# A change to a kernel

A Trainium2 kernel in Tile for eight cores. Each change is traced through the code before it is run; then its result is given, and at the end why.

## The inputs

From the reference program:

~~~python
kernel_name = 'mk_seq_preln_d1_jaxref_r8_22c363'
~~~

The reference program's inputs, by name, type and shape, before any split over the cores:

~~~text
L0_attn_tokens: bfloat16 [32, 256, 128]
L0_attn_norm_w: bfloat16 [128]
L0_attn_Wq: bfloat16 [128, 1024]
L0_attn_Wkv: bfloat16 [128, 2048]
L0_attn_Wo: bfloat16 [1024, 128]
L0_attn_q_gamma: bfloat16 [16, 64]
L0_attn_k_gamma: bfloat16 [16, 64]
L0_ffn_w1: bfloat16 [512, 128]
L0_ffn_b1: bfloat16 [512]
L0_ffn_w2: bfloat16 [128, 512]
L0_ffn_b2: bfloat16 [128]
~~~

## The kernel

This version passes the check below.

~~~python
from concourse import mybir
import concourse.bass as bass
from concourse.masks import make_identity
AF = mybir.ActivationFunctionType
ALU = mybir.AluOpType
AX = mybir.AxisListType
BF = mybir.dt.bfloat16
F16 = mybir.dt.float16
F32 = mybir.dt.float32
I32 = mybir.dt.int32
NB = 4
H = 16
DH = 64
SCL = 64.0 / 50.0
CAP = 50.0 / 8.0
EPS_LN = 1e-5
EPS_RMS = 1.1920929e-07
def input_shard_spec():
    return {"L0_attn_tokens": (("core_a", "core_b", "hbm"), None, None)}
def newton_rsqrt(nc, pool, y, x, shape, iters=2, tag="nr"):
    s = pool.tile(shape, I32, name=tag + "_s")
    t = pool.tile(shape, F32, name=tag + "_t")
    cur = pool.tile(shape, F32, name=tag + "_y")
    nc.vector.tensor_scalar(s[:], x.bitcast(I32), 1, None, op0=ALU.logical_shift_right)
    nc.vector.tensor_scalar(cur[:].bitcast(I32), s[:], -1.0, float(0x5F3759DF), op0=ALU.mult, op1=ALU.add)
    for k in range(iters):
        nc.vector.scalar_tensor_tensor(t[:], x, -0.5, cur[:], op0=ALU.mult, op1=ALU.mult)
        nc.vector.tensor_tensor(t[:], t[:], cur[:], op=ALU.mult)
        dst = y if k == iters - 1 else cur[:]
        nc.vector.scalar_tensor_tensor(dst, t[:], 1.5, cur[:], op0=ALU.add, op1=ALU.mult)
def kernel(tc, ins, outs):
    nc = tc.nc
    tokens = ins["L0_attn_tokens"]
    out = outs[0]
    from contextlib import ExitStack
    with ExitStack() as es:
        cst = es.enter_context(tc.tile_pool(name="cst", bufs=1))
        wk = es.enter_context(tc.tile_pool(name="wk", bufs=2))
        pp = es.enter_context(tc.tile_pool(name="pp", bufs=2))
        ps_s = es.enter_context(tc.tile_pool(name="ps_s", bufs=2, space=bass.MemoryType.PSUM))
        ps_o = es.enter_context(tc.tile_pool(name="ps_o", bufs=1, space=bass.MemoryType.PSUM))
        ps_m = es.enter_context(tc.tile_pool(name="ps_m", bufs=2, space=bass.MemoryType.PSUM))
        x = cst.tile([128, NB, 2, 128], BF, name="x")
        for b in range(NB):
            nc.sync.dma_start(out=x[:, b], in_=tokens[b].rearrange("(p t) d -> p t d", t=2))
        wq = cst.tile([128, 1024], BF, name="wq")
        wkv = cst.tile([128, 2048], BF, name="wkv")
        nc.scalar.dma_start(out=wq[:], in_=ins["L0_attn_Wq"][:, :])
        nc.scalar.dma_start(out=wkv[:], in_=ins["L0_attn_Wkv"][:, :])
        nw = cst.tile([128, 1], BF, name="nw")
        nc.sync.dma_start(out=nw[:], in_=ins["L0_attn_norm_w"][:].rearrange("(p f) -> p f", f=1))
        gall = cst.tile([32, 64], BF, name="gall")
        nc.sync.dma_start(out=gall[0:16, :], in_=ins["L0_attn_q_gamma"][:, :])
        nc.sync.dma_start(out=gall[16:32, :], in_=ins["L0_attn_k_gamma"][:, :])
        wo = cst.tile([128, 8, 128], BF, name="wo")
        nc.sync.dma_start(out=wo[:], in_=ins["L0_attn_Wo"][:, :].rearrange("(c p) d -> p c d", p=128))
        w1 = cst.tile([128, 4, 128], BF, name="w1")
        nc.sync.dma_start(out=w1[:], in_=ins["L0_ffn_w1"][:, :].rearrange("(c p) d -> p c d", p=128))
        w2 = cst.tile([128, 512], BF, name="w2")
        nc.sync.dma_start(out=w2[:], in_=ins["L0_ffn_w2"][:, :])
        b1 = cst.tile([128, 4], BF, name="b1")
        nc.sync.dma_start(out=b1[:], in_=ins["L0_ffn_b1"][:].rearrange("(c p) -> p c", p=128))
        b2 = cst.tile([1, 128], BF, name="b2")
        nc.sync.dma_start(out=b2[:], in_=ins["L0_ffn_b2"][:].rearrange("(f p) -> f p", f=1))
        ident = cst.tile([128, 128], BF, name="ident")
        make_identity(nc, ident[:])
        ones2 = cst.tile([128, 2], BF, name="ones2")
        nc.gpsimd.memset(ones2[:], 0.0)
        nc.gpsimd.memset(ones2[0:64, 0:1], 1.0)
        nc.gpsimd.memset(ones2[64:128, 1:2], 1.0)
        ones1 = cst.tile([1, 128], BF, name="ones1")
        nc.gpsimd.memset(ones1[:], 1.0)
        ncap = cst.tile([128, 1], F32, name="ncap")
        nc.gpsimd.memset(ncap[:], -CAP)
        g1 = cst.tile([32, 64], F32, name="g1")
        nc.gpsimd.tensor_scalar(g1[:], gall[:], 1.0, None, op0=ALU.add)
        sel = cst.tile([32, 32, 64], BF, name="sel")
        nc.gpsimd.tensor_copy(sel[:], g1[:].unsqueeze(1).to_broadcast([32, 32, 64]))
        nc.gpsimd.affine_select(out=sel[:], in_=sel[:], pattern=[[-1, 32], [0, 64]], compare_op=ALU.is_equal,
                                fill=0.0, base=0, channel_multiplier=1)
        st = cst.tile([128, 8, 6], F32, name="st")
        mv = cst.tile([128, 8, 2], F32, name="mv")
        xn = cst.tile([128, 8, 128], BF, name="xn")
        xnT = cst.tile([128, 8, 128], BF, name="xnT")
        rs = cst.tile([128, 8], F32, name="rs")
        vv = cst.tile([128, 8], F32, name="vv")
        for t in range(8):
            nc.vector.bn_stats(st[:, t, :], x[:, t // 2, t % 2, :])
        for t in range(8):
            nc.vector.bn_aggr(mv[:, t, :], st[:, t, :])
        nc.vector.tensor_scalar(vv[:], mv[:, :, 1], 1.0 + EPS_RMS, EPS_RMS * EPS_LN, op0=ALU.mult, op1=ALU.add)
        newton_rsqrt(nc, wk, rs[:], vv[:], [128, 8], iters=3, tag="n8")
        for t in range(8):
            nc.vector.tensor_scalar(xn[:, t], x[:, t // 2, t % 2, :], mv[:, t, 0:1], rs[:, t:t + 1],
                                    op0=ALU.subtract, op1=ALU.mult)
        nwf = cst.tile([128, 1], F32, name="nwf")
        nc.vector.tensor_copy(nwf[:], nw[:])
        for g in range(2):
            pt = ps_m.tile([128, 512], BF, name="mmb", tag="mm")
            for k in range(4):
                nc.tensor.transpose(pt[:, 128 * k:128 * k + 128], xn[:, 4 * g + k], ident[:])
            nc.vector.tensor_scalar(xnT[:, 4 * g:4 * g + 4].rearrange("p a b -> p (a b)"), pt[:], nwf[:, 0:1], None,
                                    op0=ALU.mult)
        sg1 = cst.tile([128, 4, 128], BF, name="sg1")
        nc.scalar.sign(sg1[:], w1[:])
        sg2 = cst.tile([128, 512], BF, name="sg2")
        nc.scalar.sign(sg2[:], w2[:])
        al1 = cst.tile([128, 4], F32, name="al1")
        al2 = cst.tile([128, 1], F32, name="al2")
        nc.vector.tensor_reduce(al1[:], w1[:], op=ALU.add, axis=AX.X, apply_absolute_value=True)
        nc.vector.tensor_reduce(al2[:], w2[:], op=ALU.add, axis=AX.X, apply_absolute_value=True)
        nc.vector.tensor_scalar(al1[:], al1[:], 1.0 / 128.0, None, op0=ALU.mult)
        nc.vector.tensor_scalar(al2[:], al2[:], 1.0 / 512.0, None, op0=ALU.mult)
        bw2 = cst.tile([128, 512], BF, name="bw2")
        nc.vector.tensor_scalar(bw2[:], sg2[:], al2[:, 0:1], None, op0=ALU.mult)
        b1f = cst.tile([128, 4], F32, name="b1f")
        nc.vector.tensor_copy(b1f[:], b1[:])
        w1T = cst.tile([128, 4, 128], BF, name="w1T")
        w2T = cst.tile([128, 4, 128], BF, name="w2T")
        qk = cst.tile([128, NB, 16, 256], BF, name="qk")
        v = cst.tile([128, NB, 2, H, 65], BF, name="v")
        nc.gpsimd.memset(v[:, :, :, :, 64:65], 1.0)
        x1 = cst.tile([128, 8, 128], F32, name="x1")
        x2T = cst.tile([128, 8, 128], BF, name="x2T")
        def project(b):
            rhs = xnT[:, 2 * b:2 * b + 2].rearrange("p a b -> p (a b)")
            raw = wk.tile([128, 16, 256], BF, name="raw")
            sq = wk.tile([128, 16, 256], BF, name="sq")
            for g in range(8):
                pt = ps_m.tile([128, 2, 256], F32, name="mm", tag="mm")
                for k in range(2):
                    c = 2 * g + k
                    w = wq[:, 128 * c:128 * c + 128] if c < 8 else wkv[:, 128 * (c - 8):128 * (c - 8) + 128]
                    nc.tensor.matmul(pt[:, k], w, rhs, start=True, stop=True)
                nc.vector.tensor_copy(raw[:, 2 * g:2 * g + 2], pt[:])
                nc.gpsimd.tensor_tensor(sq[:, 2 * g:2 * g + 2], raw[:, 2 * g:2 * g + 2], raw[:, 2 * g:2 * g + 2], op=ALU.mult)
            ss = ps_m.tile([128, 2, 32], F32, name="mms", tag="mm")
            for t in range(2):
                for c in range(16):
                    nc.tensor.matmul(ss[:, t, 2 * c:2 * c + 2], sq[:, c, 128 * t:128 * t + 128], ones2[:], start=True, stop=True)
            sv = wk.tile([128, 2, 32], F32, name="sv")
            nc.vector.tensor_scalar(sv[:], ss[:], 1e-24, None, op0=ALU.max)
            r = wk.tile([128, 2, 32], BF, name="r")
            newton_rsqrt(nc, wk, r[:], sv[:], [128, 2, 32], iters=2, tag="n64")
            rp = ps_m.tile([32, 2, 128], BF, name="mmr", tag="mm")
            for t in range(2):
                nc.tensor.transpose(rp[:, t], r[:, t], ident[:])
            rT = wk.tile([32, 256], BF, name="rT")
            nc.vector.tensor_copy(rT[:], rp[:].rearrange("p a b -> p (a b)"))
            for g in range(8):
                pt = ps_m.tile([128, 2, 256], F32, name="mm", tag="mm")
                for k in range(2):
                    c = 2 * g + k
                    nc.tensor.matmul(pt[:, k], sel[:, 2 * c:2 * c + 2, :].rearrange("p a b -> p (a b)"), rT[:], start=True, stop=True)
                nc.vector.tensor_tensor(qk[:, b, 2 * g:2 * g + 2], raw[:, 2 * g:2 * g + 2], pt[:], op=ALU.mult)
            for t in range(2):
                for g in range(2):
                    pt = ps_m.tile([128, 8, 64], F32, name="mmv", tag="mm")
                    nc.tensor.matmul(pt[:].rearrange("p a b -> p (a b)"), xnT[:, 2 * b + t], wkv[:, 1024 + 512 * g:1536 + 512 * g],
                                     start=True, stop=True)
                    nc.vector.tensor_copy(v[:, b, t, 8 * g:8 * g + 8, 0:64], pt[:])
        def scores(b, g):
            tt = pp.tile([128, 4, 1024], F16, name="tt")
            pT = pp.tile([128, 4, 2, 2, 256], BF, name="pT")
            for k in range(4):
                c = 4 * g + k
                sp = ps_s.tile([128, 2, 2, 256], F32, name="sp")
                for jt in range(2):
                    for h2 in range(2):
                        lo = 64 * h2
                        nc.tensor.matmul(sp[:, h2, jt], qk[lo:lo + 64, b, 8 + c, 128 * jt:128 * jt + 128],
                                         qk[lo:lo + 64, b, c, :], start=True, stop=True)
                nc.scalar.activation(tt[:, k], sp[:].rearrange("p a b c -> p (a b c)"), AF.Tanh, scale=SCL)
            nc.scalar.activation(pT[:].rearrange("p a b c d -> p (a b c d)"), tt[:].rearrange("p a b -> p (a b)"),
                                 AF.Exp, bias=ncap[:, 0:1], scale=CAP)
            return pT
        oTs = {}
        def values(b, g, pT):
            for it in range(2):
                op = ps_o.tile([128, 2, 512], F32, name="op")
                for k in range(8):
                    dst = op[:, k // 4, 65 * (k % 4):65 * (k % 4) + 65]
                    for jt in range(2):
                        nc.tensor.matmul(dst, pT[:, k // 2, k % 2, jt, 128 * it:128 * it + 128], v[:, b, jt, 8 * g + k, :],
                                         start=(jt == 0), stop=(jt == 1))
                o4 = op[:, :, 0:260].rearrange("p a (h d) -> p a h d", h=4)
                rd = wk.tile([128, 2, 4], F32, name="rd")
                nc.vector.reciprocal(rd[:], o4[:, :, :, 64])
                on = wk.tile([128, 2, 4, 64], BF, name="on")
                nc.vector.tensor_tensor(on[:], o4[:, :, :, 0:64], rd[:].unsqueeze(3).to_broadcast([128, 2, 4, 64]), op=ALU.mult)
                tp = ps_m.tile([128, 4, 128], BF, name="mmt", tag="mm")
                onf = on[:].rearrange("p a h d -> p (a h d)")
                for k in range(4):
                    nc.tensor.transpose(tp[:, k], onf[:, 128 * k:128 * k + 128], ident[:])
                if (b, it) not in oTs:
                    oTs[(b, it)] = wk.tile([128, 8, 128], BF, name=f"oT{it}")
                nc.vector.tensor_copy(oTs[(b, it)][:, 4 * g:4 * g + 4], tp[:])
        def attn_out(b):
            for it in range(2):
                t = 2 * b + it
                oT = oTs[(b, it)]
                ap = ps_m.tile([128, 128], F32, name="mma", tag="mm")
                for c in range(8):
                    nc.tensor.matmul(ap[:], oT[:, c], wo[:, c], start=(c == 0), stop=(c == 7))
                nc.vector.tensor_tensor(x1[:, t], ap[:], x[:, b, it, :], op=ALU.add)
                s6 = wk.tile([128, 6], F32, name="s6")
                nc.vector.bn_stats(s6[:], x1[:, t])
                m2 = wk.tile([128, 2], F32, name="m2")
                nc.vector.bn_aggr(m2[:], s6[:])
                ve = wk.tile([128, 1], F32, name="ve")
                nc.vector.tensor_scalar(ve[:], m2[:, 1:2], EPS_LN, None, op0=ALU.add)
                r2 = wk.tile([128, 1], F32, name="r2")
                newton_rsqrt(nc, wk, r2[:], ve[:], [128, 1], iters=3, tag="n1")
                x2 = wk.tile([128, 128], BF, name="x2")
                nc.vector.tensor_scalar(x2[:], x1[:, t], m2[:, 0:1], r2[:, 0:1], op0=ALU.subtract, op1=ALU.mult)
                tp = ps_m.tile([128, 128], BF, name="mmx", tag="mm")
                nc.tensor.transpose(tp[:], x2[:], ident[:])
                nc.vector.tensor_copy(x2T[:, t], tp[:])
        def ffn(bs):
            n = 256 * len(bs)
            t0 = 2 * bs[0]
            hT = wk.tile([128, 4, 512], BF, name="hT")
            for c in range(4):
                pt = ps_m.tile([128, 512], F32, name="mmh", tag="mm")
                nc.tensor.matmul(pt[:, 0:n], w1T[:, c], x2T[:, t0:t0 + 2 * len(bs)].rearrange("p a b -> p (a b)"), start=True, stop=True)
                nc.scalar.activation(hT[:, c, 0:n], pt[:, 0:n], AF.Gelu, bias=b1f[:, c:c + 1], scale=al1[:, c:c + 1])
            fin = wk.tile([128, 4, 128], BF, name="fin")
            for k in range(2 * len(bs)):
                pt = ps_m.tile([128, 128], F32, name="mmf", tag="mm")
                nc.tensor.matmul(pt[:], ones1[:], b2[:], start=True, stop=False)
                for c in range(4):
                    nc.tensor.matmul(pt[:], hT[:, c, 128 * k:128 * k + 128], w2T[:, c], start=False, stop=(c == 3))
                nc.vector.tensor_tensor(fin[:, k], pt[:], x1[:, t0 + k], op=ALU.add)
            return fin
        project(0)
        for src, dstT in ((sg1, w1T), (bw2, w2T)):
            pt = ps_m.tile([128, 4, 128], BF, name="mmw", tag="mm")
            for k in range(4):
                nc.tensor.transpose(pt[:, k], src[:, k] if src is sg1 else src[:, 128 * k:128 * k + 128], ident[:])
            nc.vector.tensor_copy(dstT[:], pt[:])
        prev = None
        for b in range(NB):
            for g in range(2):
                cur = (b, g, scores(b, g))
                if g == 0 and b + 1 < NB:
                    project(b + 1)
                if prev is not None:
                    values(*prev)
                    if prev[1] == 1:
                        attn_out(prev[0])
                prev = cur
        values(*prev)
        attn_out(prev[0])
        every = cst.tile([128, 2, 8, 512], BF, name="every")
        for half in range(2):
            fin = ffn([2 * half, 2 * half + 1])
            with tc.collective(replica_groups=[list(range(8))], shared_outs=[every[:, half]], sems=1) as cc:
                (recv,) = cc.sems
                inc = cc.remote_dma_broadcast_einops(every[:, half], fin[:].rearrange("p a b -> p (a b)"), remote_sem=recv, repeat="R p f -> S p R f")
                cc.wait_inc(recv, 16, acquire=[every[:, half]])
            for bb in range(2):
                b = 2 * half + bb
                nc.sync.dma_start(out=out.rearrange("(r b) (p t) d -> b p r (t d)", r=8, t=2)[b],
                                  in_=every[:, half, :, 256 * bb:256 * bb + 256])
~~~

## The check

Each version is built for the chip and then run in the instruction-level simulator with its race detector on. The run must end, and the outputs must be finite and agree with the reference within bounds. A version can fail by a data race, a semaphore race, a deadlock, NaN or inf, wrong values, a read of memory that it has not written, or a refusal by the build. The simulator fills memory that was never written with NaN and refuses most reads of bytes that still belong to an earlier tile. Tile gives a tile its slot at its first write; tiles of one tag take their slots in the order in which the code first writes them, while other ready work may be reordered; a deadlock over slots is found when the kernel is built.

## Change 1, to the kernel above

~~~diff
--- before.py
+++ after.py
@@ -1,3 +1,4 @@
+from contextlib import ExitStack
 from concourse import mybir
 import concourse.bass as bass
 from concourse.masks import make_identity
@@ -10,73 +11,89 @@
 I32 = mybir.dt.int32
 NB = 4
 H = 16
-DH = 64
 SCL = 64.0 / 50.0
 CAP = 50.0 / 8.0
 EPS_LN = 1e-5
 EPS_RMS = 1.1920929e-07
+GMIN = 2.0 ** -20
 def input_shard_spec():
     return {"L0_attn_tokens": (("core_a", "core_b", "hbm"), None, None)}
-def newton_rsqrt(nc, pool, y, x, shape, iters=2, tag="nr"):
+def rsqrt_newton(nc, pool, y, x, shape, iters, tag, eng="v"):
     s = pool.tile(shape, I32, name=tag + "_s")
     t = pool.tile(shape, F32, name=tag + "_t")
     cur = pool.tile(shape, F32, name=tag + "_y")
     nc.vector.tensor_scalar(s[:], x.bitcast(I32), 1, None, op0=ALU.logical_shift_right)
     nc.vector.tensor_scalar(cur[:].bitcast(I32), s[:], -1.0, float(0x5F3759DF), op0=ALU.mult, op1=ALU.add)
     for k in range(iters):
-        nc.vector.scalar_tensor_tensor(t[:], x, -0.5, cur[:], op0=ALU.mult, op1=ALU.mult)
-        nc.vector.tensor_tensor(t[:], t[:], cur[:], op=ALU.mult)
         dst = y if k == iters - 1 else cur[:]
-        nc.vector.scalar_tensor_tensor(dst, t[:], 1.5, cur[:], op0=ALU.add, op1=ALU.mult)
+        if eng == "v":
+            nc.vector.scalar_tensor_tensor(t[:], x, -0.5, cur[:], op0=ALU.mult, op1=ALU.mult)
+            nc.vector.tensor_tensor(t[:], t[:], cur[:], op=ALU.mult)
+            nc.vector.scalar_tensor_tensor(dst, t[:], 1.5, cur[:], op0=ALU.add, op1=ALU.mult)
+        else:
+            nc.gpsimd.tensor_tensor(t[:], x, cur[:], op=ALU.mult)
+            nc.gpsimd.tensor_tensor(t[:], t[:], cur[:], op=ALU.mult)
+            nc.gpsimd.tensor_scalar(t[:], t[:], -0.5, 1.5, op0=ALU.mult, op1=ALU.add)
+            nc.gpsimd.tensor_tensor(dst, t[:], cur[:], op=ALU.mult)
 def kernel(tc, ins, outs):
     nc = tc.nc
     tokens = ins["L0_attn_tokens"]
     out = outs[0]
-    from contextlib import ExitStack
     with ExitStack() as es:
         cst = es.enter_context(tc.tile_pool(name="cst", bufs=1))
         wk = es.enter_context(tc.tile_pool(name="wk", bufs=2))
         pp = es.enter_context(tc.tile_pool(name="pp", bufs=2))
+        dr = es.enter_context(tc.tile_pool(name="dr", bufs=2, space=bass.MemoryType.DRAM))
         ps_s = es.enter_context(tc.tile_pool(name="ps_s", bufs=2, space=bass.MemoryType.PSUM))
         ps_o = es.enter_context(tc.tile_pool(name="ps_o", bufs=1, space=bass.MemoryType.PSUM))
         ps_m = es.enter_context(tc.tile_pool(name="ps_m", bufs=2, space=bass.MemoryType.PSUM))
         x = cst.tile([128, NB, 2, 128], BF, name="x")
-        for b in range(NB):
+        wq = cst.tile([128, 1024], BF, name="wq")
+        wk_raw = cst.tile([128, 1024], BF, name="wk_raw")
+        wv = cst.tile([128, 1024], BF, name="wv")
+        gq = cst.tile([128, 1024], BF, name="gq")
+        gk = cst.tile([128, 1024], BF, name="gk")
+        gpart = cst.tile([128, 2, 8], BF, name="gpart")
+        nw = cst.tile([128, 1], BF, name="nw")
+        wo = cst.tile([128, 8, 128], BF, name="wo")
+        w1 = cst.tile([128, 4, 128], BF, name="w1")
+        w2 = cst.tile([128, 512], BF, name="w2")
+        b1 = cst.tile([128, 4], BF, name="b1")
+        b2 = cst.tile([1, 128], BF, name="b2")
+        def flat_bcast(ap):
+            f = ap[:, :].flatten()
+            return f.unsqueeze(0).to_broadcast([128, 1024])
+        nc.sync.dma_start(out=x[:, 0], in_=tokens[0].rearrange("(p t) d -> p t d", t=2))
+        nc.scalar.dma_start(out=wk_raw[:], in_=ins["L0_attn_Wkv"][:, 0:1024])
+        nc.gpsimd.dma_start(out=nw[:], in_=ins["L0_attn_norm_w"][:].rearrange("(p f) -> p f", f=1))
+        nc.sync.dma_start(out=gq[:], in_=flat_bcast(ins["L0_attn_q_gamma"]))
+        nc.gpsimd.dma_start(out=gk[:], in_=flat_bcast(ins["L0_attn_k_gamma"]))
+        nc.scalar.dma_start(out=wq[:], in_=ins["L0_attn_Wq"][:, :])
+        nc.sync.dma_start(out=wv[:], in_=ins["L0_attn_Wkv"][:, 1024:2048])
+        for j, nm in enumerate(("L0_attn_q_gamma", "L0_attn_k_gamma")):
+            nc.gpsimd.dma_start(out=gpart[:, j], in_=ins[nm][:, :].rearrange("(c two) d -> (two d) c", two=2))
+        for b in range(1, NB):
             nc.sync.dma_start(out=x[:, b], in_=tokens[b].rearrange("(p t) d -> p t d", t=2))
-        wq = cst.tile([128, 1024], BF, name="wq")
-        wkv = cst.tile([128, 2048], BF, name="wkv")
-        nc.scalar.dma_start(out=wq[:], in_=ins["L0_attn_Wq"][:, :])
-        nc.scalar.dma_start(out=wkv[:], in_=ins["L0_attn_Wkv"][:, :])
-        nw = cst.tile([128, 1], BF, name="nw")
-        nc.sync.dma_start(out=nw[:], in_=ins["L0_attn_norm_w"][:].rearrange("(p f) -> p f", f=1))
-        gall = cst.tile([32, 64], BF, name="gall")
-        nc.sync.dma_start(out=gall[0:16, :], in_=ins["L0_attn_q_gamma"][:, :])
-        nc.sync.dma_start(out=gall[16:32, :], in_=ins["L0_attn_k_gamma"][:, :])
-        wo = cst.tile([128, 8, 128], BF, name="wo")
+        nc.scalar.dma_start(out=w1[:], in_=ins["L0_ffn_w1"][:, :].rearrange("(c p) d -> p c d", p=128))
+        nc.sync.dma_start(out=w2[:], in_=ins["L0_ffn_w2"][:, :])
         nc.sync.dma_start(out=wo[:], in_=ins["L0_attn_Wo"][:, :].rearrange("(c p) d -> p c d", p=128))
-        w1 = cst.tile([128, 4, 128], BF, name="w1")
-        nc.sync.dma_start(out=w1[:], in_=ins["L0_ffn_w1"][:, :].rearrange("(c p) d -> p c d", p=128))
-        w2 = cst.tile([128, 512], BF, name="w2")
-        nc.sync.dma_start(out=w2[:], in_=ins["L0_ffn_w2"][:, :])
-        b1 = cst.tile([128, 4], BF, name="b1")
-        nc.sync.dma_start(out=b1[:], in_=ins["L0_ffn_b1"][:].rearrange("(c p) -> p c", p=128))
-        b2 = cst.tile([1, 128], BF, name="b2")
-        nc.sync.dma_start(out=b2[:], in_=ins["L0_ffn_b2"][:].rearrange("(f p) -> f p", f=1))
+        nc.gpsimd.dma_start(out=b1[:], in_=ins["L0_ffn_b1"][:].rearrange("(c p) -> p c", p=128))
+        nc.gpsimd.dma_start(out=b2[:], in_=ins["L0_ffn_b2"][:].rearrange("(f p) -> f p", f=1))
         ident = cst.tile([128, 128], BF, name="ident")
         make_identity(nc, ident[:])
-        ones2 = cst.tile([128, 2], BF, name="ones2")
-        nc.gpsimd.memset(ones2[:], 0.0)
-        nc.gpsimd.memset(ones2[0:64, 0:1], 1.0)
-        nc.gpsimd.memset(ones2[64:128, 1:2], 1.0)
+        ncap = cst.tile([128, 1], F32, name="ncap")
+        nc.vector.memset(ncap[:], -CAP)
+        erms = cst.tile([128, 1], F32, name="erms")
+        nc.vector.memset(erms[:], EPS_RMS * EPS_LN)
         ones1 = cst.tile([1, 128], BF, name="ones1")
-        nc.gpsimd.memset(ones1[:], 1.0)
-        ncap = cst.tile([128, 1], F32, name="ncap")
-        nc.gpsimd.memset(ncap[:], -CAP)
-        g1 = cst.tile([32, 64], F32, name="g1")
-        nc.gpsimd.tensor_scalar(g1[:], gall[:], 1.0, None, op0=ALU.add)
-        sel = cst.tile([32, 32, 64], BF, name="sel")
-        nc.gpsimd.tensor_copy(sel[:], g1[:].unsqueeze(1).to_broadcast([32, 32, 64]))
-        nc.gpsimd.affine_select(out=sel[:], in_=sel[:], pattern=[[-1, 32], [0, 64]], compare_op=ALU.is_equal,
+        nc.vector.memset(ones1[:], 1.0)
+        wsum = cst.tile([128, 8, 2, 2], BF, name="wsum")
+        nc.vector.memset(wsum[:], 0.0)
+        nc.vector.memset(wsum[0:64, :, 0, 0:1], 1.0)
+        nc.vector.memset(wsum[64:128, :, 0, 1:2], 1.0)
+        sel = cst.tile([16, 16, 64], BF, name="sel")
+        nc.gpsimd.memset(sel[:], 1.0)
+        nc.gpsimd.affine_select(out=sel[:], in_=sel[:], pattern=[[-1, 16], [0, 64]], compare_op=ALU.is_equal,
                                 fill=0.0, base=0, channel_multiplier=1)
         st = cst.tile([128, 8, 6], F32, name="st")
         mv = cst.tile([128, 8, 2], F32, name="mv")
@@ -84,181 +101,283 @@
         xnT = cst.tile([128, 8, 128], BF, name="xnT")
         rs = cst.tile([128, 8], F32, name="rs")
         vv = cst.tile([128, 8], F32, name="vv")
-        for t in range(8):
-            nc.vector.bn_stats(st[:, t, :], x[:, t // 2, t % 2, :])
-        for t in range(8):
-            nc.vector.bn_aggr(mv[:, t, :], st[:, t, :])
-        nc.vector.tensor_scalar(vv[:], mv[:, :, 1], 1.0 + EPS_RMS, EPS_RMS * EPS_LN, op0=ALU.mult, op1=ALU.add)
-        newton_rsqrt(nc, wk, rs[:], vv[:], [128, 8], iters=3, tag="n8")
-        for t in range(8):
-            nc.vector.tensor_scalar(xn[:, t], x[:, t // 2, t % 2, :], mv[:, t, 0:1], rs[:, t:t + 1],
-                                    op0=ALU.subtract, op1=ALU.mult)
         nwf = cst.tile([128, 1], F32, name="nwf")
-        nc.vector.tensor_copy(nwf[:], nw[:])
-        for g in range(2):
-            pt = ps_m.tile([128, 512], BF, name="mmb", tag="mm")
-            for k in range(4):
-                nc.tensor.transpose(pt[:, 128 * k:128 * k + 128], xn[:, 4 * g + k], ident[:])
-            nc.vector.tensor_scalar(xnT[:, 4 * g:4 * g + 4].rearrange("p a b -> p (a b)"), pt[:], nwf[:, 0:1], None,
-                                    op0=ALU.mult)
-        sg1 = cst.tile([128, 4, 128], BF, name="sg1")
-        nc.scalar.sign(sg1[:], w1[:])
-        sg2 = cst.tile([128, 512], BF, name="sg2")
-        nc.scalar.sign(sg2[:], w2[:])
-        al1 = cst.tile([128, 4], F32, name="al1")
-        al2 = cst.tile([128, 1], F32, name="al2")
-        nc.vector.tensor_reduce(al1[:], w1[:], op=ALU.add, axis=AX.X, apply_absolute_value=True)
-        nc.vector.tensor_reduce(al2[:], w2[:], op=ALU.add, axis=AX.X, apply_absolute_value=True)
-        nc.vector.tensor_scalar(al1[:], al1[:], 1.0 / 128.0, None, op0=ALU.mult)
-        nc.vector.tensor_scalar(al2[:], al2[:], 1.0 / 512.0, None, op0=ALU.mult)
-        bw2 = cst.tile([128, 512], BF, name="bw2")
-        nc.vector.tensor_scalar(bw2[:], sg2[:], al2[:, 0:1], None, op0=ALU.mult)
-        b1f = cst.tile([128, 4], F32, name="b1f")
-        nc.vector.tensor_copy(b1f[:], b1[:])
-        w1T = cst.tile([128, 4, 128], BF, name="w1T")
-        w2T = cst.tile([128, 4, 128], BF, name="w2T")
-        qk = cst.tile([128, NB, 16, 256], BF, name="qk")
-        v = cst.tile([128, NB, 2, H, 65], BF, name="v")
-        nc.gpsimd.memset(v[:, :, :, :, 64:65], 1.0)
+        def norm1(t0, n, fast):
+            for t in range(t0, t0 + n):
+                nc.vector.bn_stats(st[:, t, :], x[:, t // 2, t % 2, :])
+            for t in range(t0, t0 + n):
+                nc.vector.bn_aggr(mv[:, t, :], st[:, t, :])
+            if fast:
+                nc.scalar.activation(vv[:, t0:t0 + n], mv[:, t0:t0 + n, 1], AF.Sqrt, scale=1.0 + EPS_RMS, bias=erms[:, 0:1])
+                nc.vector.reciprocal(rs[:, t0:t0 + n], vv[:, t0:t0 + n])
+            else:
+                nc.vector.tensor_scalar(vv[:, t0:t0 + n], mv[:, t0:t0 + n, 1], 1.0 + EPS_RMS, EPS_RMS * EPS_LN, op0=ALU.mult, op1=ALU.add)
+                rsqrt_newton(nc, wk, rs[:, t0:t0 + n], vv[:, t0:t0 + n], [128, n], 3, "n1", eng="p")
+            for t in range(t0, t0 + n):
+                nc.vector.tensor_scalar(xn[:, t], x[:, t // 2, t % 2, :], mv[:, t, 0:1], rs[:, t:t + 1],
+                                        op0=ALU.subtract, op1=ALU.mult)
+            for t in range(t0, t0 + n, 2):
+                pt = ps_m.tile([128, 256], BF, name="mmb", tag="mm")
+                for k in range(2):
+                    nc.tensor.transpose(pt[:, 128 * k:128 * k + 128], xn[:, t + k], ident[:])
+                nc.vector.tensor_scalar(xnT[:, t:t + 2].rearrange("p a b -> p (a b)"), pt[:], nwf[:, 0:1], None, op0=ALU.mult)
+        g = cst.tile([128, 1024], BF, name="g")
+        wkg = cst.tile([128, 1024], BF, name="wkg")
+        gp = cst.tile([128, 8], F32, name="gp")
+        gz = cst.tile([128, 8], F32, name="gz")
+        def fold_gamma():
+            g1 = cst.tile([128, 1024], F32, name="g1")
+            gz1 = cst.tile([128, 1024], F32, name="gz1")
+            nc.vector.tensor_scalar(gk[:], gk[:], 1.0, None, op0=ALU.add)
+            nc.vector.scalar_tensor_tensor(g1[:], gq[:], 1.0, gk[:], op0=ALU.add, op1=ALU.mult)
+            nc.vector.tensor_scalar(gz1[:], g1[:], 0.0, GMIN, op0=ALU.is_equal, op1=ALU.mult)
+            nc.vector.tensor_tensor(g[:], g1[:], gz1[:], op=ALU.add)
+            nc.vector.tensor_tensor(wkg[:], wk_raw[:], g[:], op=ALU.mult)
+            gkp = cst.tile([128, 8], BF, name="gkp")
+            nc.vector.tensor_scalar(gkp[:], gpart[:, 1], 1.0, None, op0=ALU.add)
+            nc.vector.scalar_tensor_tensor(gp[:], gpart[:, 0], 1.0, gkp[:], op0=ALU.add, op1=ALU.mult)
+            nc.vector.tensor_scalar(gz[:], gp[:], 0.0, GMIN, op0=ALU.is_equal, op1=ALU.mult)
+            gb = cst.tile([128, 8], BF, name="gb")
+            nc.vector.tensor_tensor(gb[:], gp[:], gz[:], op=ALU.add)
+            nc.vector.tensor_tensor(gp[:], gb[:], gb[:], op=ALU.mult)
+            nc.vector.reciprocal(gp[:], gp[:])
+            nc.vector.tensor_copy(wsum[0:64, :, 1, 0], gp[0:64])
+            nc.vector.tensor_copy(wsum[64:128, :, 1, 1], gp[64:128])
+        qks, vs = {}, {}
+        def qk_of(b):
+            if b not in qks:
+                qks[b] = wk.tile([128, 8, 2, 256], BF, name="qk")
+            return qks[b]
+        def v_of(b):
+            if b not in vs:
+                vs[b] = wk.tile([128, 2, H, 65], BF, name="v")
+                nc.gpsimd.memset(vs[b][:, :, :, 64:65], 1.0)
+            return vs[b]
         x1 = cst.tile([128, 8, 128], F32, name="x1")
         x2T = cst.tile([128, 8, 128], BF, name="x2T")
-        def project(b):
+        raws, sqs = {}, {}
+        def w_of(c, j):
+            return (wkg if j else wq)[:, 128 * c:128 * c + 128]
+        def proj_tile(b, c, evac="v", square="p"):
             rhs = xnT[:, 2 * b:2 * b + 2].rearrange("p a b -> p (a b)")
-            raw = wk.tile([128, 16, 256], BF, name="raw")
-            sq = wk.tile([128, 16, 256], BF, name="sq")
-            for g in range(8):
-                pt = ps_m.tile([128, 2, 256], F32, name="mm", tag="mm")
-                for k in range(2):
-                    c = 2 * g + k
-                    w = wq[:, 128 * c:128 * c + 128] if c < 8 else wkv[:, 128 * (c - 8):128 * (c - 8) + 128]
-                    nc.tensor.matmul(pt[:, k], w, rhs, start=True, stop=True)
-                nc.vector.tensor_copy(raw[:, 2 * g:2 * g + 2], pt[:])
-                nc.gpsimd.tensor_tensor(sq[:, 2 * g:2 * g + 2], raw[:, 2 * g:2 * g + 2], raw[:, 2 * g:2 * g + 2], op=ALU.mult)
-            ss = ps_m.tile([128, 2, 32], F32, name="mms", tag="mm")
+            if b not in raws:
+                raws[b] = wk.tile([128, 8, 2, 256], BF, name="raw")
+                sqs[b] = wk.tile([128, 8, 2, 256], BF, name="sq")
+            raw, sq = raws[b], sqs[b]
+            pt = ps_m.tile([128, 2, 256], F32, name="mm", tag="mm")
+            for j in range(2):
+                nc.tensor.matmul(pt[:, j], w_of(c, j), rhs, start=True, stop=True)
+            if evac == "v":
+                nc.vector.tensor_copy(raw[:, c], pt[:])
+            else:
+                nc.scalar.copy(raw[:, c], pt[:])
+            if square == "a":
+                nc.scalar.square(sq[:, c], pt[:])
+            else:
+                nc.gpsimd.tensor_tensor(sq[:, c], raw[:, c], raw[:, c], op=ALU.mult)
+        def head_norm(b, c0, n, fast):
+            sq = sqs[b]
+            ss = ps_m.tile([128, 2, n, 2, 2], F32, name="mms", tag="mm")
             for t in range(2):
-                for c in range(16):
-                    nc.tensor.matmul(ss[:, t, 2 * c:2 * c + 2], sq[:, c, 128 * t:128 * t + 128], ones2[:], start=True, stop=True)
-            sv = wk.tile([128, 2, 32], F32, name="sv")
-            nc.vector.tensor_scalar(sv[:], ss[:], 1e-24, None, op0=ALU.max)
-            r = wk.tile([128, 2, 32], BF, name="r")
-            newton_rsqrt(nc, wk, r[:], sv[:], [128, 2, 32], iters=2, tag="n64")
-            rp = ps_m.tile([32, 2, 128], BF, name="mmr", tag="mm")
+                for c in range(n):
+                    for j in range(2):
+                        nc.tensor.matmul(ss[:, t, c, j], sq[:, c0 + c, j, 128 * t:128 * t + 128], wsum[:, c0 + c, j], start=True, stop=True)
+            ssf = ss[:].rearrange("p a b c d -> p (a b c d)")
+            m = 8 * n
+            sv = wk.tile([128, m], F32, name=f"sv{m}")
+            nc.vector.tensor_scalar(sv[:], ssf, 1e-24, None, op0=ALU.max)
+            r = wk.tile([128, 2, 4 * n], BF, name=f"r{m}")
+            rf = r[:].rearrange("p a b -> p (a b)")
+            if fast:
+                sd = wk.tile([128, m], F32, name=f"sd{m}")
+                nc.scalar.sqrt(sd[:], sv[:])
+                with nc.allow_low_precision(reason="bf16 scale"):
+                    nc.vector.reciprocal(rf, sd[:])
+            else:
+                rsqrt_newton(nc, wk, rf, sv[:], [128, m], 2, f"n{m}")
+            rp = ps_m.tile([4 * n, 2, 128], BF, name=f"mmr{n}", tag="mm")
             for t in range(2):
                 nc.tensor.transpose(rp[:, t], r[:, t], ident[:])
-            rT = wk.tile([32, 256], BF, name="rT")
+            rT = wk.tile([4 * n, 256], BF, name=f"rT{n}")
             nc.vector.tensor_copy(rT[:], rp[:].rearrange("p a b -> p (a b)"))
-            for g in range(8):
+            return rT
+        def scale_psum(b, c0, n, rT):
+            for c in range(n):
                 pt = ps_m.tile([128, 2, 256], F32, name="mm", tag="mm")
-                for k in range(2):
-                    c = 2 * g + k
-                    nc.tensor.matmul(pt[:, k], sel[:, 2 * c:2 * c + 2, :].rearrange("p a b -> p (a b)"), rT[:], start=True, stop=True)
-                nc.vector.tensor_tensor(qk[:, b, 2 * g:2 * g + 2], raw[:, 2 * g:2 * g + 2], pt[:], op=ALU.mult)
-            for t in range(2):
-                for g in range(2):
-                    pt = ps_m.tile([128, 8, 64], F32, name="mmv", tag="mm")
-                    nc.tensor.matmul(pt[:].rearrange("p a b -> p (a b)"), xnT[:, 2 * b + t], wkv[:, 1024 + 512 * g:1536 + 512 * g],
-                                     start=True, stop=True)
-                    nc.vector.tensor_copy(v[:, b, t, 8 * g:8 * g + 8, 0:64], pt[:])
-        def scores(b, g):
-            tt = pp.tile([128, 4, 1024], F16, name="tt")
-            pT = pp.tile([128, 4, 2, 2, 256], BF, name="pT")
+                for j in range(2):
+                    o = 4 * c + 2 * j
+                    nc.tensor.matmul(pt[:, j], sel[:, o:o + 2, :].rearrange("p a b -> p (a b)"), rT[:], start=True, stop=True)
+                nc.vector.tensor_tensor(qk_of(b)[:, c0 + c], raws[b][:, c0 + c], pt[:], op=ALU.mult)
+        def bcast_dma(rT):
+            rd = dr.tile([32, 256], BF, name="rdram")
+            nc.sync.dma_start(out=rd[:], in_=rT[:])
+            R = wk.tile([128, 16, 256], BF, name="R")
+            for h2 in range(2):
+                src = rd[:].rearrange("(c h) t -> h c t", h=2)[h2].unsqueeze(0).to_broadcast([64, 16, 256])
+                nc.sync.dma_start(out=R[64 * h2:64 * h2 + 64], in_=src)
+            return R
+        def scale_sbuf(b, c0, n, R, eng):
+            eng.tensor_tensor(qk_of(b)[:, c0:c0 + n].rearrange("p a b c -> p (a b c)"),
+                              raws[b][:, c0:c0 + n].rearrange("p a b c -> p (a b c)"),
+                              R[:, 2 * c0:2 * c0 + 2 * n].rearrange("p a b -> p (a b)"), op=ALU.mult)
+        def v_tile(b, t, gg, eng="v"):
+            pt = ps_m.tile([128, 8, 64], F32, name="mmv", tag="mm")
+            nc.tensor.matmul(pt[:].rearrange("p a b -> p (a b)"), xnT[:, 2 * b + t], wv[:, 512 * gg:512 * gg + 512],
+                             start=True, stop=True)
+            if eng == "v":
+                nc.vector.tensor_copy(v_of(b)[:, t, 8 * gg:8 * gg + 8, 0:64], pt[:])
+            else:
+                nc.scalar.copy(v_of(b)[:, t, 8 * gg:8 * gg + 8, 0:64], pt[:])
+        tts, pTs = {}, {}
+        def score_tile(b, gg, k):
+            if k == 0:
+                tts[b, gg] = pp.tile([128, 4, 1024], F16, name="tt")
+                pTs[b, gg] = pp.tile([128, 4, 2, 2, 256], BF, name="pT")
+            c = 4 * gg + k
+            sp = ps_s.tile([128, 2, 2, 256], F32, name="sp")
+            for jt in range(2):
+                for h2 in range(2):
+                    lo = 64 * h2
+                    nc.tensor.matmul(sp[:, h2, jt], qk_of(b)[lo:lo + 64, c, 1, 128 * jt:128 * jt + 128],
+                                     qk_of(b)[lo:lo + 64, c, 0, :], start=True, stop=True)
+            nc.scalar.activation(tts[b, gg][:, k], sp[:].rearrange("p a b c -> p (a b c)"), AF.Tanh, scale=SCL)
+        def exp_tile(b, gg):
+            nc.scalar.activation(pTs[b, gg][:].rearrange("p a b c d -> p (a b c d)"),
+                                 tts[b, gg][:].rearrange("p a b -> p (a b)"), AF.Exp, bias=ncap[:, 0:1], scale=CAP)
+        oTs = {}
+        def values(b, gg, it):
+            pT = pTs[b, gg]
+            op = ps_o.tile([128, 2, 512], F32, name="op")
+            for k in range(8):
+                dst = op[:, k // 4, 65 * (k % 4):65 * (k % 4) + 65]
+                for jt in range(2):
+                    nc.tensor.matmul(dst, pT[:, k // 2, k % 2, jt, 128 * it:128 * it + 128], v_of(b)[:, jt, 8 * gg + k, :],
+                                     start=(jt == 0), stop=(jt == 1))
+            o4 = op[:, :, 0:260].rearrange("p a (h d) -> p a h d", h=4)
+            rd = wk.tile([128, 2, 4], F32, name="rd")
+            nc.vector.reciprocal(rd[:], o4[:, :, :, 64])
+            on = wk.tile([128, 2, 4, 64], BF, name="on")
+            nc.vector.tensor_tensor(on[:], o4[:, :, :, 0:64], rd[:].unsqueeze(3).to_broadcast([128, 2, 4, 64]), op=ALU.mult)
+            tp = ps_m.tile([128, 4, 128], BF, name="mmt", tag="mm")
+            onf = on[:].rearrange("p a h d -> p (a h d)")
             for k in range(4):
-                c = 4 * g + k
-                sp = ps_s.tile([128, 2, 2, 256], F32, name="sp")
-                for jt in range(2):
-                    for h2 in range(2):
-                        lo = 64 * h2
-                        nc.tensor.matmul(sp[:, h2, jt], qk[lo:lo + 64, b, 8 + c, 128 * jt:128 * jt + 128],
-                                         qk[lo:lo + 64, b, c, :], start=True, stop=True)
-                nc.scalar.activation(tt[:, k], sp[:].rearrange("p a b c -> p (a b c)"), AF.Tanh, scale=SCL)
-            nc.scalar.activation(pT[:].rearrange("p a b c d -> p (a b c d)"), tt[:].rearrange("p a b -> p (a b)"),
-                                 AF.Exp, bias=ncap[:, 0:1], scale=CAP)
-            return pT
-        oTs = {}
-        def values(b, g, pT):
-            for it in range(2):
-                op = ps_o.tile([128, 2, 512], F32, name="op")
-                for k in range(8):
-                    dst = op[:, k // 4, 65 * (k % 4):65 * (k % 4) + 65]
-                    for jt in range(2):
-                        nc.tensor.matmul(dst, pT[:, k // 2, k % 2, jt, 128 * it:128 * it + 128], v[:, b, jt, 8 * g + k, :],
-                                         start=(jt == 0), stop=(jt == 1))
-                o4 = op[:, :, 0:260].rearrange("p a (h d) -> p a h d", h=4)
-                rd = wk.tile([128, 2, 4], F32, name="rd")
-                nc.vector.reciprocal(rd[:], o4[:, :, :, 64])
-                on = wk.tile([128, 2, 4, 64], BF, name="on")
-                nc.vector.tensor_tensor(on[:], o4[:, :, :, 0:64], rd[:].unsqueeze(3).to_broadcast([128, 2, 4, 64]), op=ALU.mult)
-                tp = ps_m.tile([128, 4, 128], BF, name="mmt", tag="mm")
-                onf = on[:].rearrange("p a h d -> p (a h d)")
-                for k in range(4):
-                    nc.tensor.transpose(tp[:, k], onf[:, 128 * k:128 * k + 128], ident[:])
-                if (b, it) not in oTs:
-                    oTs[(b, it)] = wk.tile([128, 8, 128], BF, name=f"oT{it}")
-                nc.vector.tensor_copy(oTs[(b, it)][:, 4 * g:4 * g + 4], tp[:])
-        def attn_out(b):
+                nc.tensor.transpose(tp[:, k], onf[:, 128 * k:128 * k + 128], ident[:])
+            if (b, it) not in oTs:
+                oTs[(b, it)] = wk.tile([128, 8, 128], BF, name=f"oT{it}")
+            nc.vector.tensor_copy(oTs[(b, it)][:, 4 * gg:4 * gg + 4], tp[:])
+        def attn_out(b, eng):
+            m2 = wk.tile([128, 2, 2], F32, name="m2")
             for it in range(2):
                 t = 2 * b + it
-                oT = oTs[(b, it)]
                 ap = ps_m.tile([128, 128], F32, name="mma", tag="mm")
                 for c in range(8):
-                    nc.tensor.matmul(ap[:], oT[:, c], wo[:, c], start=(c == 0), stop=(c == 7))
+                    nc.tensor.matmul(ap[:], oTs[(b, it)][:, c], wo[:, c], start=(c == 0), stop=(c == 7))
                 nc.vector.tensor_tensor(x1[:, t], ap[:], x[:, b, it, :], op=ALU.add)
                 s6 = wk.tile([128, 6], F32, name="s6")
                 nc.vector.bn_stats(s6[:], x1[:, t])
-                m2 = wk.tile([128, 2], F32, name="m2")
-                nc.vector.bn_aggr(m2[:], s6[:])
-                ve = wk.tile([128, 1], F32, name="ve")
-                nc.vector.tensor_scalar(ve[:], m2[:, 1:2], EPS_LN, None, op0=ALU.add)
-                r2 = wk.tile([128, 1], F32, name="r2")
-                newton_rsqrt(nc, wk, r2[:], ve[:], [128, 1], iters=3, tag="n1")
+                nc.vector.bn_aggr(m2[:, it], s6[:])
+            ve = wk.tile([128, 2], F32, name="ve")
+            nc.vector.tensor_scalar(ve[:], m2[:, :, 1], EPS_LN, None, op0=ALU.add)
+            r2 = wk.tile([128, 2], F32, name="r2")
+            rsqrt_newton(nc, wk, r2[:], ve[:], [128, 2], 3, "n2", eng=eng)
+            tp = ps_m.tile([128, 2, 128], BF, name="mmx", tag="mm")
+            for it in range(2):
                 x2 = wk.tile([128, 128], BF, name="x2")
-                nc.vector.tensor_scalar(x2[:], x1[:, t], m2[:, 0:1], r2[:, 0:1], op0=ALU.subtract, op1=ALU.mult)
-                tp = ps_m.tile([128, 128], BF, name="mmx", tag="mm")
-                nc.tensor.transpose(tp[:], x2[:], ident[:])
-                nc.vector.tensor_copy(x2T[:, t], tp[:])
-        def ffn(bs):
-            n = 256 * len(bs)
-            t0 = 2 * bs[0]
-            hT = wk.tile([128, 4, 512], BF, name="hT")
+                nc.vector.tensor_scalar(x2[:], x1[:, 2 * b + it], m2[:, it, 0:1], r2[:, it:it + 1], op0=ALU.subtract, op1=ALU.mult)
+                nc.tensor.transpose(tp[:, it], x2[:], ident[:])
+            nc.vector.tensor_copy(x2T[:, 2 * b:2 * b + 2], tp[:])
+        sg1 = cst.tile([128, 4, 128], BF, name="sg1")
+        sg2 = cst.tile([128, 512], BF, name="sg2")
+        al1 = cst.tile([128, 4], F32, name="al1")
+        al2 = cst.tile([128, 1], F32, name="al2")
+        bw2 = cst.tile([128, 512], BF, name="bw2")
+        b1f = cst.tile([128, 4], F32, name="b1f")
+        w1T = cst.tile([128, 4, 128], BF, name="w1T")
+        w2T = cst.tile([128, 4, 128], BF, name="w2T")
+        def ffn_weights():
+            nc.scalar.sign(sg1[:], w1[:])
+            nc.scalar.sign(sg2[:], w2[:])
+            nc.vector.tensor_reduce(al1[:], w1[:], op=ALU.add, axis=AX.X, apply_absolute_value=True)
+            nc.vector.tensor_reduce(al2[:], w2[:], op=ALU.add, axis=AX.X, apply_absolute_value=True)
+            nc.vector.tensor_scalar(al1[:], al1[:], 1.0 / 128.0, None, op0=ALU.mult)
+            nc.vector.tensor_scalar(al2[:], al2[:], 1.0 / 512.0, None, op0=ALU.mult)
+            nc.vector.tensor_scalar(bw2[:], sg2[:], al2[:, 0:1], None, op0=ALU.mult)
+            nc.vector.tensor_copy(b1f[:], b1[:])
+        def ffn_transposes():
+            for src, dstT in ((sg1, w1T), (bw2, w2T)):
+                pt = ps_m.tile([128, 4, 128], BF, name="mmw", tag="mm")
+                for k in range(4):
+                    nc.tensor.transpose(pt[:, k], src[:, k] if src is sg1 else src[:, 128 * k:128 * k + 128], ident[:])
+                nc.vector.tensor_copy(dstT[:], pt[:])
+        every = cst.tile([128, NB, 8, 256], BF, name="every")
+        def ffn(b):
+            hT = wk.tile([128, 4, 256], BF, name="hT")
             for c in range(4):
-                pt = ps_m.tile([128, 512], F32, name="mmh", tag="mm")
-                nc.tensor.matmul(pt[:, 0:n], w1T[:, c], x2T[:, t0:t0 + 2 * len(bs)].rearrange("p a b -> p (a b)"), start=True, stop=True)
-                nc.scalar.activation(hT[:, c, 0:n], pt[:, 0:n], AF.Gelu, bias=b1f[:, c:c + 1], scale=al1[:, c:c + 1])
-            fin = wk.tile([128, 4, 128], BF, name="fin")
-            for k in range(2 * len(bs)):
+                pt = ps_m.tile([128, 256], F32, name="mmh", tag="mm")
+                nc.tensor.matmul(pt[:], w1T[:, c], x2T[:, 2 * b:2 * b + 2].rearrange("p a b -> p (a b)"), start=True, stop=True)
+                nc.scalar.activation(hT[:, c], pt[:], AF.Gelu, bias=b1f[:, c:c + 1], scale=al1[:, c:c + 1])
+            fin = wk.tile([128, 2, 128], BF, name="fin")
+            for k in range(2):
                 pt = ps_m.tile([128, 128], F32, name="mmf", tag="mm")
                 nc.tensor.matmul(pt[:], ones1[:], b2[:], start=True, stop=False)
                 for c in range(4):
                     nc.tensor.matmul(pt[:], hT[:, c, 128 * k:128 * k + 128], w2T[:, c], start=False, stop=(c == 3))
-                nc.vector.tensor_tensor(fin[:, k], pt[:], x1[:, t0 + k], op=ALU.add)
-            return fin
-        project(0)
-        for src, dstT in ((sg1, w1T), (bw2, w2T)):
-            pt = ps_m.tile([128, 4, 128], BF, name="mmw", tag="mm")
+                nc.vector.tensor_tensor(fin[:, k], pt[:], x1[:, 2 * b + k], op=ALU.add)
+            with tc.collective(replica_groups=[list(range(8))], shared_outs=[every[:, b]], sems=1) as cc:
+                (recv,) = cc.sems
+                cc.remote_dma_broadcast_einops(every[:, b], fin[:].rearrange("p a b -> p (a b)"), remote_sem=recv, repeat="R p f -> S p R f")
+                cc.wait_inc(recv, 16, acquire=[every[:, b]])
+            nc.sync.dma_start(out=out.rearrange("(r b) (p t) d -> b p r (t d)", r=8, t=2)[b], in_=every[:, b])
+        nc.vector.tensor_copy(nwf[:], nw[:])
+        norm1(0, 2, True)
+        fold_gamma()
+        for c in range(4):
+            proj_tile(0, c, "v", "a")
+        rT0 = head_norm(0, 0, 4, True)
+        scale_psum(0, 0, 4, rT0)
+        for t in range(2):
+            v_tile(0, t, 0, "a")
+        for c in range(4, 8):
+            proj_tile(0, c, "a", "p")
+        for t in range(2):
+            v_tile(0, t, 1, "a")
+        Rs = {}
+        def P2(b):
+            Rs[b] = bcast_dma(head_norm(b, 0, 8, False))
+        def C(b, c0, n, eng):
+            scale_sbuf(b, c0, n, Rs[b], eng)
+        bg = {}
+        def add(b, gg, k, f, *a):
+            bg.setdefault((b, gg, k), []).append((f, a))
+        add(0, 0, 0, lambda: scale_psum(0, 4, 4, head_norm(0, 4, 4, False)))
+        norm1(2, 6, False)
+        add(0, 0, 3, ffn_weights)
+        add(0, 1, 3, ffn_transposes)
+        for b in range(1, NB):
+            for i in range(8):
+                add(b - 1, 0, i // 2, proj_tile, b, i)
+            add(b - 1, 0, 3, P2, b)
+            for t in range(2):
+                for gg in range(2):
+                    add(b - 1, 1, 1, v_tile, b, t, gg)
+            for c0 in (0, 2, 4, 6):
+                add(b - 1, 1, 2, C, b, c0, 2, nc.gpsimd if c0 in (4, 6) else nc.vector)
+        units = [(b, gg) for b in range(NB) for gg in range(2)]
+        prev = None
+        for u in units:
             for k in range(4):
-                nc.tensor.transpose(pt[:, k], src[:, k] if src is sg1 else src[:, 128 * k:128 * k + 128], ident[:])
-            nc.vector.tensor_copy(dstT[:], pt[:])
-        prev = None
+                score_tile(*u, k)
+                if prev is not None:
+                    if k < 2:
+                        values(*prev, k)
+                    if k == 2 and prev[1] == 1:
+                        attn_out(prev[0], "p")
+                for f, a in bg.get((*u, k), []):
+                    f(*a)
+            exp_tile(*u)
+            prev = u
+        for it in range(2):
+            values(*prev, it)
+        attn_out(prev[0], "v")
         for b in range(NB):
-            for g in range(2):
-                cur = (b, g, scores(b, g))
-                if g == 0 and b + 1 < NB:
-                    project(b + 1)
-                if prev is not None:
-                    values(*prev)
-                    if prev[1] == 1:
-                        attn_out(prev[0])
-                prev = cur
-        values(*prev)
-        attn_out(prev[0])
-        every = cst.tile([128, 2, 8, 512], BF, name="every")
-        for half in range(2):
-            fin = ffn([2 * half, 2 * half + 1])
-            with tc.collective(replica_groups=[list(range(8))], shared_outs=[every[:, half]], sems=1) as cc:
-                (recv,) = cc.sems
-                inc = cc.remote_dma_broadcast_einops(every[:, half], fin[:].rearrange("p a b -> p (a b)"), remote_sem=recv, repeat="R p f -> S p R f")
-                cc.wait_inc(recv, 16, acquire=[every[:, half]])
-            for bb in range(2):
-                b = 2 * half + bb
-                nc.sync.dma_start(out=out.rearrange("(r b) (p t) d -> b p r (t d)", r=8, t=2)[b],
-                                  in_=every[:, half, :, 256 * bb:256 * bb + 256])
+            ffn(b)
~~~

### Trace

1. Hunks in order.
 - Import moved. `newton_rsqrt` becomes `rsqrt_newton` with a GpSimd branch, tags `n1`, `n2`, `n32`, `n64`.
 - Pools: new DRAM pool `dr`, bufs 2. PSUM pools unchanged.
 - Loads: `wkv` is split into `wk_raw` and `wv`. `gq`, `gk` are broadcast rows, `gpart` is a per-partition gamma, and several loads move to the GpSimd queue.
 - Constants: `wsum` replaces `ones2`, `sel` shrinks to [16,16,64], `erms` is new.
 - `norm1` splits the first norm in two calls. `fold_gamma` puts both gammas into the K weights.
 - `qk`, `v`, `raw`, `sq` become per-batch `wk` tiles with two slots. `raw` is laid out [c, j, token].
 - `project` is split into `proj_tile`, `head_norm`, `scale_psum`, `bcast_dma`/`scale_sbuf`, `v_tile`.
 - `values` and `attn_out` are finer. `ffn` runs per batch with four collectives; `fin` is [128,2,128].
 - A table `bg` places background work by (b, gg, k).

2. PSUM space. `sp` is 2*2*256*4 = 4096 bytes, two banks, times two slots: 4. `op` is two banks. Tag `mm` has two slots of at most 2 KiB: 2. The total is 8 of 8, as printed. `ss` at n=8 is 2*8*2*2*4 = 256 bytes, and `tp` in `attn_out` is 512 bytes, so the tag stays at one bank.

3. SBUF space. In `cst`: `x` and five weight/gamma tiles 12288, `wo` 2048, `w1`+`w2` 2048, `sel` 2048, `xn`+`xnT` 4096, `g`+`wkg` 4096, `g1`+`gz1` 8192, `x1` 4096, `x2T` 2048, five FFN tiles 5120, `every` 16384, small tiles about 2 KiB: about 64 KiB. In `wk` per slot: `qk`, `raw`, `sq`, `R` 8192 each, `v` 4160, `oT0`+`oT1` 4096, `hT` 2048, the rest about 5 KiB: about 48 KiB, doubled to 96. `pp` is 2*(8192+8192) = 32 KiB. About 192 KiB against roughly 208 usable leaves more than 10 KiB.

4. Is the gamma fold right? `gq` and `gk` flatten [16,64], so column 64h+d holds head h, the order of the weight columns. `wkg = wk_raw * g` with g = (1+gq)(1+gk). `gpart` uses "(c two) d -> (two d) c": partition 64h2+d, column c is head 2c+h2, matching row 64h2+d of K chunk c. `gb` repeats the same roundings (`gkp` BF, then F32 product, then BF) as `g`. `wsum[..., 1, h2]` is 1/gb², so the sum over d of (k*g)²/g² gives the unscaled norm. Q keeps ones at `wsum[:, :, 0]`. Then q̂·(g k̂) equals the old product. A zero g becomes 2^-20 and 1/g² = 2^40, finite. Rounding stays of bf16 size.

5. Index order in `head_norm`. `ss[t, c, j, h]` flattens to t*4n + 4c + 2j + h; `r` is [2, 4n]; the transposes give row 4c+2j+h. `scale_psum` with n=4 takes `o = 4c+2j`, last 14, so `sel[:, 14:16]` fits 16 rows, and lhsT [16,128] meets rT [16,256]. For n=8, `bcast_dma` splits row (c' h) with c' = 2c+j, and `R[:, 2*c0:2*c0+2*n]` flattens as `raws[b][:, c0:c0+n]` does: 4*256 = 1024 elements for n=2. Both halves of `R`, partitions 0–63 and 64–127, are written by the two `h2` transfers.

6. Does the DRAM read see the write? `rd` is a Tile DRAM tile; its two reads follow the write from `rT`. The Trainium skill warns that one queue does not order two DMAs and that the completion semaphore must be awaited. The access goes through a tracked tile from `dr.tile`, so the dependency generates that wait; same queue order is not relied upon.

7. Order of first writes and uses. Before the units: `norm1(0, 2, True)`, `fold_gamma`, projections c 0..3, `scale_psum(0,0,4)`, V gg 0, c 4..7, V gg 1, `norm1(2, 6, False)`. Unit (0,0) scores read c 0..3: written. At (0,0,0) the lambda norms c 4..7, then `proj_tile(1,0)` and `(1,1)`. Unit (0,1) reads c 4..7: written. At (0,0,3): `ffn_weights`, tiles 6 and 7, then `P2(1)`, so all eight `sq` chunks exist. (0,1,1) writes v(1), (0,1,2) writes qk(1), before `score_tile(1,0,0)`. For b=3 the same sits in units (2,0) and (2,1).

8. Two slots per tag: can a cycle arise? raw(2)/sq(2) are first written at (1,0,0); raw(0) was last read at (0,0,0). qk(2) starts at (1,1,2); qk(0)'s last score is (0,1,3). v(2) starts with its memset at (1,1,1); v(0) is last read by `values(0,1,1)` in unit (1,0), k=1. v(3) at (2,1,1) follows v(1)'s last read at (2,0), k=1. pT(u) is first written by `exp_tile`, and pT(u-2) was read in unit u-1. oT(b) fills over two units and is read at (b+1,0), k=2. In `mm` no code keeps a tile waiting on two later ones. No cycle appears.

9. Bank conflicts. In `proj_tile(0, c, "v", "a")` both `nc.vector.tensor_copy(raw[:, c], pt[:])` and `nc.scalar.square(sq[:, c], pt[:])` read one bank. The Trainium skill's page on PSUM says such a read pair collides on the chip. Tile serialises any two engines on one bank of one tensor, so the two reads run apart. Score matmuls of row tiles 0 and 64 write `sp[:, h2]`, which are different banks.

10. Legality. The GpSimd branch touches `vv`, `rs`, `ve`, `r2`, `t`, `cur`, all SBUF; GpSimd squares read `raw`, not PSUM. The bf16 reciprocal sits under `allow_low_precision`. `nc.scalar.square`, `nc.scalar.sqrt` and `.flatten()` are new names; the printed lines do not show their definitions. `gpart` moves 1024 two-byte runs per tensor, slow but of the same strided form as `b1`. `v[..., 64:65]` is memset per tile and columns 0:64 come from four `v_tile` calls, so no byte is unwritten.

11. First norm, fast path: Sqrt(var*(1+EPS_RMS) + EPS_RMS*EPS_LN), then reciprocal, the same argument as the Newton path. `erms` is memset before. The GpSimd Newton step computes (1.5 - 0.5 x y²) y, equal to the vector form.

12. Collectives. Four of them; `every[:, b]` are disjoint, [128,8,256] each, and the out view [b] is p, r, (t d) = 256. Each waits for 16 on its own `recv`. What is new is that `fin` has two slots for four batches: fin(2) overwrites fin(0), the source of an earlier broadcast. Can the add for batch 2 land while that send is still reading? `fin[:]` is an operand of a tracked instruction, so the release of the slot depends on it; how a remote send's local completion is counted is not printed. This stays the residual doubt.

13. Weighing. No step found a wrong index, missing write, cycle or overflow. The riskiest new access is the reuse of `fin` under the broadcast, closed by Tile's slot release over all accessors of the tile; next are the helper names that are not printed. The forecast is that the version passes.

Verdict before the run: it passes the check (chance of passing: 75 in 100).

### Result

The version passed the check.

## Why change 1 passed

A near version read memory that it had not written, or went out of bounds:

~~~text
concourse.bass_interp.WorkerFailure: Worker process crashed during simulation: 1 (exit code 1), 2 (exit code 1), 3 (exit code 1), 4 (exit code 1), 5 (exit code 1), 6 (exit code 1), 7 (exit code 1), 8 (exit code 1)
Worker 1 raised RuntimeError: Attempt to read data for sbuf tensor xnT_165 (id: 28) accessed memory that's uninitialized
(The other workers' errors are in this exception's `raised`, and on stderr.)
~~~

From that version to this one:

~~~diff
--- before.py
+++ after.py
@@ -351,5 +351,5 @@
             bg.setdefault((b, gg, k), []).append((f, a))
         add(0, 0, 0, lambda: scale_psum(0, 4, 4, head_norm(0, 4, 4, False)))
-        add(0, 0, 1, norm1, 2, 6, False)
+        norm1(2, 6, False)
         add(0, 0, 3, ffn_weights)
         add(0, 1, 3, ffn_transposes)
~~~

The easiest place to break is the order of `norm1` against the first projections of batch 1. `proj_tile(1, 0)` and `proj_tile(1, 1)` are queued with `add(b - 1, 0, i // 2, proj_tile, b, i)` and traced at (0, 0, 0). Their `rhs` is `xnT[:, 2 * b:2 * b + 2]`, that is `xnT[:, 2:4]`, and only `norm1(2, 6, False)` writes those columns. The line stands as a direct call before the unit loop, so every read is traced after its write and Tile orders them.

The near version had `add(0, 0, 1, norm1, 2, 6, False)`. The call then ran at (0, 0, 1), after both projections of (0, 0, 0) had been traced. A read traced before the write gets no dependency on it; Tile only holds the later write behind the earlier read. The message names tensor `xnT_165` as uninitialized. It does not name the reading instruction, which is likely the matmul of `proj_tile(1, 0)`.

The deciding rule comes from the code's trace order together with the message: `xnT` must be written before it is read in the order in which the code issues them. The old kernel was protected because it filled all of `xnT` before `project(0)`.

On a chip. No chip run of this version is shown, and a pass in the simulator leaves that open.

The trace in hindsight. The forecast was right. Step 7 decided it: it places `norm1(2, 6, False)` before the units and `proj_tile(1,0)` at (0,0,0). It never says that these projections read `xnT[:, 2:4]`, so the closing fact is only implied, and step 13 ranks the reuse of `fin` as the riskiest access instead.

Step 12 is false in "Each waits for 16 on its own `recv`": `cc.wait_inc` executes nothing by default, and the later `nc.sync.dma_start` reading `every[:, b]` waits for the count. Step 1 is false in two small places: `raw` and `sq` were per-batch `wk` tiles with two slots already, and `attn_out` did not become finer, since it still takes a whole batch and now shares one Newton call between its two tiles. The space sums recount correctly.

The pass settles, for the simulator, the `fin` doubt of step 12 and the helper names of step 10 whose definitions are not printed. Step 12 also rested on unprinted send completion.

To carry over. When a change turns straight-line code into a table of deferred calls keyed by loop position, list for each deferred reader the slice it reads and check that the call writing that slice is issued earlier, including within the same key.
